# A change to a kernel

A Trainium2 kernel in raw Bass. Each change is traced through the code before it is run; then its result is given, and at the end why.

## The inputs

From the reference program:

~~~python
kernel_name = 'mk_metaformer_d2_conv_nchw96_09e4d5'
~~~

The reference program's inputs, by name, type and shape:

~~~text
x: float32 [2, 96, 256, 256]
L0_conv_qkv_w: float32 [288, 96]
L0_conv_qkv_b: float32 [288]
L0_conv_proj_w: float32 [96, 96]
L0_conv_proj_b: float32 [96]
L0_conv_rel_height: float32 [23, 16]
L0_conv_rel_width: float32 [23, 16]
L0_ffn_W1: float32 [384, 96]
L0_ffn_b1: float32 [384]
L0_ffn_W2: float32 [96, 384]
L0_ffn_b2: float32 [96]
L1_conv_f_w: float32 [96, 96]
L1_conv_f_b: float32 [96]
L1_conv_v_w: float32 [96, 96]
L1_conv_v_b: float32 [96]
L1_conv_proj_w: float32 [96, 96]
L1_conv_proj_b: float32 [96]
L1_conv_sim_alpha: float32 [1]
L1_conv_sim_beta: float32 [1]
L1_ffn_W1: float32 [384, 96]
L1_ffn_b1: float32 [384]
L1_ffn_W2: float32 [96, 384]
L1_ffn_b2: float32 [96]
~~~

## The kernel

This version passes the check below. Parts that the changes do not touch are left out, as marked.

~~~python
from collections import namedtuple
from contextlib import ExitStack
import numpy as np
import concourse.bass as bass
from concourse import mybir
ALU = mybir.AluOpType
ACT = mybir.ActivationFunctionType
AX = mybir.AxisListType
F32 = mybir.dt.float32
I32 = mybir.dt.int32
F16 = mybir.dt.float16
F8 = mybir.dt.float8e5
BATCH, C, SIDE = 2, 96, 256
# ... lines 14 to 21 left out
STRIPS = QS_ // WS
# ... lines 23 to 33 left out
TILES = NW // 2
HID = 4 * C
NK = HID // 128
E1, M1 = 4, 4
DC = C // E1
EM = E1 * M1
# ... lines 40 to 44 left out
N = QUADS * STRIPS
LAG_B = STRIPS + 2
LAG_C = 2 * STRIPS + 2
# ... lines 48 to 51 left out
        self.sem, self.count, self.lag = sem, count, lag
    def at(self, step, k):
        return step * self.count + (k + 1 - self.lag * self.count)
On = namedtuple("On", "ahead b1 b2 b c1 c2 c3 next_b next_c1 x2 reused")
def stage(n):
    return On(ahead=n + 1 < N, b1=n >= 1, b2=n >= 2, b=LAG_B <= n < LAG_B + N,
              c1=LAG_C <= n < LAG_C + N, c2=LAG_C < n <= LAG_C + N, c3=LAG_C + 1 < n <= LAG_C + N + 1,
              next_b=LAG_B <= n + 1 < LAG_B + N, next_c1=LAG_C <= n + 1 < LAG_C + N,
              x2=n + 2 < N, reused=n > LAG_B)
def build(nc, x, tok, consts, out, x2_kept, xn2_kept, sims_kept, top_xn, top_keys):
    with ExitStack() as ctx:
        def sb(name, shape, dt=F32):
            return ctx.enter_context(nc.sbuf_tensor(name, shape, dt))
        def signal(name, count, lag=0):
            return Signal(ctx.enter_context(nc.semaphore(name)), count, lag)
# ... lines 67 to 115 left out
        b2q = [sb(f"b2q{i}", [128, C], F16) for i in range(2)]
# ... lines 117 to 121 left out
        rs_b_chain = [sb(f"rn_{i}", [128, 32 + 12]) for i in range(4)]
        rs_x = sb("rs_x", [128, 12])
        rs_c_chain = [sb(f"rz_{i}", [128, TILES]) for i in range(4)]
        norm2 = sb("norm2", [128, 32])
        dots, cosines, sims, winners, ranks = (
            sb(name, [128, TILES * E1, M1]) for name in ("dots", "cosines", "sims", "winners", "ranks"))
# ... lines 128 to 130 left out
        mv_z = sb("mv_z", [128, TILES, 2])
# ... lines 132 to 135 left out
        y16c = sb("y16c", [128, 2, 4, C], F16)
# ... lines 137 to 146 left out
        headmask = sb("headmask", [C, E1, M1])
        order = sb("order", [128, TILES * E1, M1])
# ... lines 149 to 155 left out
        centre_b = sb("centre_b", [C, E1, M1])
        pooled_all = sb("pooled_all", [PROW, E1, M1])
        gathered = sb("gathered", [PROW, E1, M1])
# ... lines 159 to 162 left out
        agg = sb("agg", [C, E1, M1])
        mix_w = sb("mix_w", [128, 4, C])
        best = sb("best", [128, TILES * E1])
# ... lines 166 to 168 left out
        xc = [later[:, i * TILES * C:(i + 1) * TILES * C].rearrange("p (t c) -> p t c", c=C)
# ... lines 170 to 256 left out
        ft_flip = signal("ft_flip", 2, LAG_B)
        ft_ready = signal("ft_ready", 2, LAG_B)
        feat_ready = signal("feat_ready", 2, LAG_B)
        fsq_ready = signal("fsq_ready", 2, LAG_B)
        dots_ready = signal("dots_ready", 2, LAG_B)
        norm2_ready = signal("norm2_ready", 3, LAG_B)
        newton_n = signal("newton_n", 1, LAG_B)
        newton_d = signal("newton_d", 7, N - 1)
        cos_ready = signal("cos_ready", 1, LAG_B)
        exp_n_ready = signal("exp_n_ready", 1, LAG_B)
        best_step = signal("best_step", 7, LAG_B)
        simw_ready = signal("simw_ready", 1, LAG_B)
        simw_stored = semaphore("simw_stored")
        gather_ready = signal("gather_ready", 1, LAG_B)
        gather_added = signal("gather_added", 1, LAG_B)
        xc_loaded = semaphore("xc_loaded")
        simw_loaded = semaphore("simw_loaded")
        st_flip = signal("st_flip", 1, LAG_C)
        st_ready = signal("st_ready", 1, LAG_C)
# ... lines 276 to 282 stand in the diff
        zct_ready = signal("zct_ready", 2, LAG_C + 1)
        hc_ready = signal("hc_ready", 2 * NK, LAG_C + 1)
        hc_evac = signal("hc_evac", 2 * NK, LAG_C + 1)
        hc_biased = signal("hc_biased", 2 * NK, LAG_C + 1)
        hc_quant = signal("hc_quant", 2 * NK, LAG_C + 1)
        yc_ready = signal("yc_ready", 2, LAG_C + 2)
        yc_evac = signal("yc_evac", 2, LAG_C + 2)
        yc_biased = signal("yc_biased", 2, LAG_C + 2)
        xc_ready = signal("xc_ready", 2, LAG_C + 2)
        out_stored = semaphore("out_stored")
        centre_pe = signal("centre_pe", 3, 1)
        centre_dve = signal("centre_dve", 8, 1)
        newton_q = signal("newton_q", 8, 1)
        agg_pe = signal("agg_pe", 3, 2)
        agg_dve = signal("agg_dve", 5, 2)
        const_loaded = semaphore("const_loaded")
        layer1_loaded = semaphore("layer1_loaded")
        setup_dve = semaphore("setup_dve")
        gate = semaphore("gate")
# ... lines 302 to 308 left out
        def _(sp):
# ... lines 310 to 398 left out
            def store_sims(n):
                sp.wait_ge(simw_ready.sem, simw_ready.at(n, 1))
                sp.sem_inc(gate, 1)
                sp.dma_start(sims_kept[n - LAG_B, :, :], simw[:, :, :].rearrange("p t e -> p (t e)")
                             ).then_inc(simw_stored, 16)
            def load_b(n, par, reused):
# ... lines 405 to 407 left out
                sp.wait_ge(xn2_stored, (n - LAG_B) * 16 + 16)
                sp.sem_inc(gate, 1)
                sp.dma_start(xn2b[par].rearrange("p t c -> p (t c)"), xn2_kept[n - LAG_B, :, :]
# ... lines 411 to 418 left out
            def load_xc(n, par, reused):
# ... lines 420 to 424 left out
                sp.dma_start(xc[par].rearrange("p t c -> p (t c)"), x2_kept[n - LAG_C, :, :]
                             ).then_inc(xc_loaded, 16)
            def store_out(n, par):
                sp.wait_ge(xc_ready.sem, xc_ready.at(n, 2))
                sp.sem_inc(gate, 1)
                sp.dma_start(out[n - LAG_C - 2, :, :], xc[par].rearrange("p t c -> p (t c)")
                             ).then_inc(out_stored, 16)
            def strip(n, par, on, column=0):
# ... lines 433 to 437 left out
                if on.c3:
# ... lines 439 to 441 left out
                if on.c1:
                    load_xc(n, par, on.c3)
# ... lines 444 to 453 left out
            def drain(n, par, on):
                if on.c3:
                    store_out(n, par)
                if on.c1:
# ... lines 458 to 475 left out
            with sp.Fori(0, STRIPS - 1) as s:
                strip(s + 2, 0, stage(2))
            strip(LAG_B - 1, 1, stage(LAG_B - 1))
            for n in range(LAG_B, LAG_B + 2):
                strip(n, n % 2, stage(n))
            with sp.Fori(0, STRIPS // 2 - 3) as s:
                for par in range(2):
                    strip(2 * s + (LAG_B + 2 + par), par, stage(LAG_B + 2))
# ... lines 484 to 487 left out
            for j in range(2, STARTS + 1):
                first = max((j - 1) * COLUMN, LAG_C + 2)
                with sp.Fori(0, (j * COLUMN - 2 - first) // 2) as s:
# ... lines 491 to 500 left out
            with sp.Fori(0, STRIPS // 2) as s:
                for par in range(2):
                    drain(2 * s + (N + par), par, stage(N))
            for n in range(N + STRIPS, N + LAG_B):
                drain(n, n % 2, stage(n))
            with sp.Fori(0, STRIPS // 2 - 1) as s:
                for par in range(2):
                    drain(2 * s + (N + LAG_B + par), par, stage(N + LAG_B))
# ... lines 509 to 515 left out
        def _(pe):
# ... lines 517 to 538 left out
            def variance(n, c, on=None):
                if c == 0 and on and on.b:
                    pe.wait_ge(ft_ready.sem, ft_ready.at(n - 1, 2))
                elif c == 0 and on and on.b1:
# ... lines 543 to 549 left out
            def spread(n, c):
# ... lines 551 to 558 left out
                for j in range(4):
                    t = 4 * c + j
                    last = nc.tensor.transpose(work[spread_bank[c]][0:C, j * VT:(j + 1) * VT],
                                               rs_x[0:VT, t:t + 1].to_broadcast([VT, C]), ident[0:VT, 0:VT])
# ... lines 563 to 609 left out
            def attend(n, k, on):
# ... lines 611 to 629 left out
                def flip(p, e):
# ... lines 631 to 635 left out
                    if on.c3 and p == 1:
                        pe.wait_ge(yc_evac.sem, yc_evac.at(n, 1 + e))
# ... lines 638 to 641 left out
                    if on.c2 and p in (6, 7):
# ... lines 643 to 676 left out
                def flip_heads(b):
                    pe.wait_ge(heads_ready.sem, heads_ready.at(n, b + 1))
                    if b == 0:
# ... lines 680 to 685 left out
                        if on.c1:
# ... lines 687 to 705 left out
                for p in range(TILES):
                    if p + 1 < TILES:
                        scores(p + 1)
                    if p == 0:
                        if on.c3:
                            pe.wait_ge(hc_evac.sem, hc_evac.at(n - 1, 6))
                        if on.c2:
# ... lines 713 to 719 left out
                    if p == 2 and on.b:
                        for u in range(2):
# ... lines 722 to 724 left out
                            features(n, u)
                    if p == 3 and ahead:
                        variance(n + 1, 2, on)
                    if p == 4:
# ... lines 729 to 731 left out
                        if on.c2:
                            pe.wait_ge(zct_ready.sem, zct_ready.at(n, 2))
                        elif on.b:
                            pe.wait_ge(fsq_ready.sem, fsq_ready.at(n, 2))
                            pe.wait_ge(dots_ready.sem, dots_ready.at(n, 2))
# ... lines 737 to 753 left out
                    if p == 0:
                        if ahead:
                            mean(n + 1, 1)
                        if on.c3:
                            pe.wait_ge(exp_ready.sem, exp_ready.at(n, 2))
                            output_c(n, 0)
                            output_c(n, 1)
# ... lines 761 to 772 left out
                    if p == 3 and on.c2:
                        pe.wait_ge(fsq_ready.sem, fsq_ready.at(n, 2))
                        pe.wait_ge(dots_ready.sem, dots_ready.at(n, 2))
                        flip_zc(n, 0)
                        flip_zc(n, 1)
                    if p == 4 and on.c1:
                        if ahead:
                            pe.wait_ge(newton_x.sem, newton_x.at(n + 1, 1))
                        flip_sims(n, on)
# ... lines 782 to 798 left out
                    if on.c2 and p in (5, 6, 7):
                        pe.wait_ge(exp_ready.sem, exp_ready.at(n, 2 * p + 2))
                        hidden_c(n, 2 * p - 10)
                        hidden_c(n, 2 * p - 9)
# ... lines 803 to 807 left out
                if on.c1:
                    if on.c2:
# ... lines 810 to 816 left out
                if on.c1:
                    if on.c2:
# ... lines 819 to 869 left out
            def flip_features(n, u, par):
                if u == 0:
                    pe.wait_ge(b_loaded, (n - LAG_B) * 16 + 16)
# ... lines 873 to 878 left out
            def features(n, u):
                pe.wait_ge(ft_ready.sem, ft_ready.at(n, u + 1))
                for j in range(4):
                    last = mm(work[u][:, j * (C + EM):(j + 1) * (C + EM)], xn2_t[:, 4 * u + j, :],
                              wfa[:, :], start=True, stop=True)
                last.then_inc(feat_ready.sem, 1)
# ... lines 885 to 894 left out
            def flip_sims(n, on):
                pe.wait_ge(simw_loaded, (n - LAG_C) * 16 + 16)
                if on.b:
                    pe.wait_ge(ft_ready.sem, ft_ready.at(n, 2))
                for u in range(2):
                    last = nc.tensor.transpose(misc[:, u * 128:(u + 1) * 128],
                                               simw_c[:, 4 * u:4 * u + 4, :].rearrange("p t e -> p (t e)"),
                                               ident[:, :])
                last.then_inc(st_flip.sem, 1)
# ... lines 904 to 914 left out
            def hidden_c(n, i):
                u, k = i // NK, i % NK
                if k == 0:
                    pe.wait_ge(zct_ready.sem, zct_ready.at(n, u + 1))
                pe.wait_ge(hc_evac.sem, hc_evac.at(n, max(i - 1, 0)))
                pe.sem_inc(gate, 1)
                mm(hidden_bank[i % 2], w1q[1][:, k * 128:(k + 1) * 128], z8ct[:, u, :],
                   start=True, stop=True).then_inc(hc_ready.sem, 1)
            def output_c(n, u):
                pe.wait_ge(hc_quant.sem, hc_quant.at(n - 1, NK * (u + 1)))
                pe.sem_inc(gate, 1)
                for j in range(4):
                    for k in range(NK):
                        last = mm(fill[u][:, j * C:(j + 1) * C],
                                  h8c[:, k, u, j * 128:(j + 1) * 128], w2q[1][:, k, :],
                                  start=(k == 0), stop=(k == NK - 1))
                last.then_inc(yc_ready.sem, 1)
# ... lines 932 to 937 left out
                    flip_z(n, 1)
                    pe.wait_ge(zt_ready.sem, zt_ready.at(n, 2))
                    for i in range(2 * NK):
                        hidden(n, i)
                    output(n, 0)
                    output(n, 1)
                    pe.wait_ge(gather_added.sem, gather_added.at(n, 1))
                    pool(n - 1)
                    pool(n, SUMS + 2)
            def drain(n, k, on):
                if on.c3:
                    pe.wait_ge(hc_evac.sem, hc_evac.at(n, 0))
                    pe.wait_ge(y_evac.sem, y_evac.at(N, 0))
                    output_c(n, 0)
                    output_c(n, 1)
                if on.b:
                    pe.wait_ge(st_ready.sem, st_ready.at(n, 0))
# ... lines 955 to 980 stand in the diff
                    mix(n, 0, work)
                    mix(n, 1, work)
                if on.b:
                    gather(n, k % 2)
            def edge(r, n, centres, mixing, on):
                flat = gathered[:, :, :].rearrange("p e m -> p (e m)")
                if centres:
                    pe.wait_ge(centre_dve.sem, centre_dve.at(r, 1))
                if on.ahead:
                    pe.wait_ge(x1_ready.sem, x1_ready.at(n - 1, 2))
                    pe.wait_ge(q_stored.sem, q_stored.at(n, 6))
                else:
                    pe.wait_ge(st_ready.sem, st_ready.at(n, 0))
                    pe.wait_ge(mixed.sem, mixed.at(n, 0))
                if centres:
                    mm(misc[0:C, 0:M1], wft[:, :], pooled[:, :, :].rearrange("p a b -> p (a b)"),
                       start=True, stop=True).then_inc(centre_pe.sem, 1)
# ... lines 998 to 1047 left out
            with pe.Fori(3, 7) as r:
# ... lines 1049 to 1062 left out
        def _(act):
            run = nc.scalar.activation
            def setup():
                for sig in (squared, k_stored, v_stored, q_stored, exp_ready, heads_t_ready, zt_ready,
                            h_evac, h_quant, y_evac, ft_ready, fsq_ready, exp_n_ready, st_ready,
                            zct_ready, hc_evac, hc_quant, yc_evac):
# ... lines 1069 to 1074 left out
            def square(n, c):
                act.wait_ge(centred.sem, centred.at(n, c + 1))
                if c == 0:
# ... lines 1078 to 1080 left out
                    elif n > -2:
# ... lines 1082 to 1106 left out
            def attend(n, on):
# ... lines 1108 to 1114 left out
                for p in range(TILES):
# ... lines 1116 to 1140 left out
                    if p == 0:
                        if on.c3:
                            output_c(n, 0)
                            output_c(n, 1)
# ... lines 1145 to 1158 left out
                    if p == 3:
                        if on.c2:
                            store_zc(n, 0)
                            store_zc(n, 1)
# ... lines 1163 to 1167 left out
                    if p == 4:
# ... lines 1169 to 1171 left out
                        if on.c1:
# ... lines 1173 to 1179 left out
                    if on.c2 and p in (5, 6, 7):
                        hidden_c(n, 2 * p - 10)
                        hidden_c(n, 2 * p - 9)
                    if p == 6 and on.b:
                        similarity(n)
                    if on.c2 and p in (6, 7):
                        quantise_c(n, 2 * p - 12)
                        quantise_c(n, 2 * p - 11)
# ... lines 1188 to 1196 left out
                if on.c2:
                    quantise_c(n, 4)
                    quantise_c(n, 5)
# ... lines 1200 to 1235 left out
            def square_features(n, u):
                act.wait_ge(feat_ready.sem, feat_ready.at(n, u + 1))
                act.wait_ge(norm2_ready.sem, norm2_ready.at(n, 0))
                run(feat_sq[:, 4 * u:4 * u + 4, :],
                    work[u][:, 0:4 * (C + EM)].rearrange("p (t c) -> p t c", c=C + EM)[:, :, 0:C],
                    ACT.Square).then_inc(fsq_ready.sem, 1)
# ... lines 1242 to 1249 left out
            def store_zc(n, u):
                act.wait_ge(zct_flip.sem, zct_flip.at(n, u + 1))
                act.sem_inc(gate, 1)
                run(z8ct[:, u, :], work[u][0:C, :], ACT.Copy, saturate=False).then_inc(zct_ready.sem, 1)
            def hidden_c(n, i):
                act.wait_ge(hc_ready.sem, hc_ready.at(n, i + 1))
                act.wait_ge(hc_quant.sem, hc_quant.at(n, max(i - 3, 0)))
                run(h16c[:, i % 4, :], hidden_bank[i % 2], ACT.Copy).then_inc(hc_evac.sem, 1)
            def quantise_c(n, i):
                act.wait_ge(hc_biased.sem, hc_biased.at(n, i + 1))
                act.wait_ge(yc_ready.sem, yc_ready.at(n + 1, 0))
                act.sem_inc(gate, 1)
                run(h8c[:, i % NK, i // NK, :], h16c[:, i % 4, :], ACT.Copy, saturate=False
                    ).then_inc(hc_quant.sem, 1)
            def output_c(n, u):
                act.wait_ge(yc_ready.sem, yc_ready.at(n, u + 1))
                act.wait_ge(xc_ready.sem, xc_ready.at(n, 0))
                run(y16c[:, u, :, :], fill[u][:, 0:4 * C].rearrange("p (t c) -> p t c", c=C),
                    ACT.Copy).then_inc(yc_evac.sem, 1)
            def strip(n, on):
                attend(n, on)
                if not on.ahead:
                    ffn(n)
            def drain(n, on):
                if on.c3:
                    output_c(n, 0)
                    output_c(n, 1)
# ... lines 1277 to 1301 stand in the diff
                    square(n, c)
                for c in range(3):
                    store_keys(n, c)
            for i in range(6):
                store_queries(0, i)
            for n in range(2):
                strip(n, stage(n))
            with act.Fori(0, STRIPS) as s:
                strip(s + 2, stage(2))
            with act.Fori(0, STRIPS) as s:
                strip(s + LAG_B, stage(LAG_B))
            strip(LAG_C, stage(LAG_C))
            strip(LAG_C + 1, stage(LAG_C + 1))
            with act.Fori(0, N - 1 - (LAG_C + 2)) as s:
                strip(s + (LAG_C + 2), stage(LAG_C + 2))
            strip(N - 1, stage(N - 1))
            with act.Fori(0, LAG_B) as s:
                drain(s + N, stage(N))
            with act.Fori(0, LAG_C - LAG_B) as s:
                drain(s + (N + LAG_B), stage(N + LAG_B))
# ... lines 1322 to 1324 left out
        def _(dve):
            V = nc.vector
            def rsqrt_seed(chain, newton, parts, cols, at=0):
                v, y = (t[0:parts, at:at + cols] for t in (chain[0], chain[3]))
                V.tensor_scalar(y.bitcast(I32), v.bitcast(I32), -0.5, MAGIC, ALU.mult, ALU.add
                                ).then_inc(newton.sem, 1)
            def third_order(chain, step, parts, cols, newton, k, at=0):
# ... lines 1332 to 1337 left out
                V.scalar_tensor_tensor(a, b, -10.0 / 3.0, b, ALU.add, ALU.mult).then_inc(newton.sem, 1)
                dve.wait_ge(newton.sem, newton.at(step, k + 3))
                V.scalar_tensor_tensor(y, a, 5.0, y, ALU.add, ALU.mult).then_inc(newton.sem, 1)
            def second_order(chain, step, parts, cols, newton, k, finals, at=0):
# ... lines 1342 to 1347 left out
                for first, count, out_, done in finals:
                    V.scalar_tensor_tensor(out_, b[:, first:first + count], 1.5 * 0.375,
                                           y[:, first:first + count], ALU.add, ALU.mult
                                           ).then_inc(done.sem, 1)
            def rsqrt(chain, step, parts, cols, newton, base, finals, at=0):
                rsqrt_seed(chain, newton, parts, cols, at)
                third_order(chain, step, parts, cols, newton, base + 1, at)
                second_order(chain, step, parts, cols, newton, base + 5, finals, at)
            def cast_weights(layer):
# ... lines 1357 to 1362 left out
                V.tensor_copy(b2q[layer][:, :], b2e[:, :]).then_inc(setup_cast, 1)
                dve.wait_ge(setup_cast, 2 * layer + 2)
            def setup():
                for sig in (centred, newton_x, rstd_x, normed, max_ready, s_shifted, x1_ready,
                            sums_ready, heads_ready, ln1_bn, newton_c, ffn_bn, newton_f, rstd_f,
                            z_ready, h_biased, y_biased, x2_ready, dots_ready, norm2_ready, newton_n,
                            newton_d, cos_ready, best_step, simw_ready, gather_added, mixed, c_bn, newton_z, rstd_z, zc_ready,
                            hc_biased, yc_biased, xc_ready, centre_dve, newton_q, agg_dve):
# ... lines 1371 to 1377 left out
                for t in rs_b_chain:
# ... lines 1379 to 1385 left out
                V.tensor_copy(vrest[:, :, :, DH], vmask[:, None, :].to_broadcast([C, NW, NH]))
# ... lines 1387 to 1390 left out
            def centre_x(n, c):
                if c == 0:
                    if not isinstance(n, int) or n > 0:
                        dve.wait_ge(halo_ready.sem, halo_ready.at(n, 1))
                    elif n > -2:
# ... lines 1396 to 1401 left out
            def variance(n):
                dve.wait_ge(var_ready.sem, var_ready.at(n, 3))
                V.tensor_scalar(rs_b_chain[0][0:VT, 32:44], misc[0:VT, 0:12], 1e-6, None, ALU.add
# ... lines 1405 to 1410 left out
            def attend(n, on, par, slot):
                ahead, b1 = on.ahead, on.b1
                def normalise(b):
# ... lines 1414 to 1422 left out
                    V.tensor_tensor(heads_out[:, :, :, :].rearrange("p t i d -> p (t i) d"),
                                    groups[:, :, 0:DH],
                                    sums_inv[:, :, None].to_broadcast([128, 4 * NH, DH]), ALU.mult
                                    ).then_inc(heads_ready.sem, 1)
                def residual(b):
                    dve.wait_ge(proj_ready.sem, proj_ready.at(n, b + 1))
                    dve.wait_ge(res_loaded, n * 16 + 16)
                    V.tensor_tensor(x1[:, 4 * b:4 * b + 4, :], x_tok[:, 4 * b:4 * b + 4, :],
                                    misc[:, 0:4 * C].rearrange("p (t c) -> p t c", c=C), ALU.add
                                    ).then_inc(x1_ready.sem, 1)
                for p in range(TILES):
# ... lines 1434 to 1439 left out
                    V.tensor_tensor(shifted_r[:, p % 2, :, :].rearrange("p (e g) k -> p e g k", e=2),
                                    sc[:, :, :, MAIN:NKEY],
                                    maxes[:, p % 2, :, :, None].to_broadcast([128, 2, NG, REST]),
                                    ALU.subtract)
                    V.tensor_tensor(shifted[:, p % 2, :, :].rearrange("p (e g) k -> p e g k", e=2),
                                    sc[:, :, :, 0:MAIN],
                                    maxes[:, p % 2, :, :, None].to_broadcast([128, 2, NG, MAIN]),
                                    ALU.subtract).then_inc(s_shifted.sem, 1)
                    if p == 0:
                        if on.c2:
# ... lines 1450 to 1456 left out
                    if p == 1 and b1:
                        ffn_normalise(n - 1, 1, False, on.c2)
# ... lines 1459 to 1463 left out
                    if p == 2 and on.c3:
                        output_c(n, 0, par)
                        output_c(n, 1, par)
                    if p == 3:
# ... lines 1468 to 1470 left out
                        if on.c2:
                            normalise_c(n, 1 - par)
# ... lines 1473 to 1476 left out
                    if ahead and p == 4:
# ... lines 1478 to 1484 left out
                        rsqrt_seed(rs_b_chain, newton_x, parts, cols, at)
                        third_order(rs_b_chain, n + 1, parts, cols, newton_x, 2, at)
                    if p == 5:
                        if ahead:
                            at, parts, cols = (0, 128, 44) if on.b else (32, VT, 12)
                            finals = [(32 - at, 12, rs_x[0:parts, :], rstd_x)]
                            if on.b:
                                finals += [(0, 32, rs_b_chain[3][:, 0:32], newton_n)]
                            second_order(rs_b_chain, n + 1, parts, cols, newton_x, 6, finals, at)
                        elif on.b:
                            lone_root(n)
                        if on.b:
                            cosine(n)
# ... lines 1498 to 1505 left out
                    if p == 7:
# ... lines 1507 to 1509 left out
                        if on.c2:
                            hidden_c(n, 0)
                            hidden_c(n, 1)
# ... lines 1513 to 1515 left out
                        if on.c2:
                            hidden_c(n, 2)
                            hidden_c(n, 3)
# ... lines 1519 to 1526 left out
                if on.c2:
                    hidden_c(n, 4)
                    hidden_c(n, 5)
                if on.c1:
                    mix(n, 0, par, fill)
                if on.b:
                    best_of(n)
                if on.c1:
# ... lines 1535 to 1548 left out
            def ffn_normalise(n, u, with_stream, with_c=False):
                at, cols, base = (4 + TILES) * u, 4, 8 * u
                if with_c:
                    dve.wait_ge(c_bn.sem, c_bn.at(n + 1, 2))
                    V.tensor_scalar(rs_v[:, at + 4:at + 4 + TILES], mv_z[:, :, 1], 1e-5, None, ALU.add)
                dve.wait_ge(ffn_bn.sem, ffn_bn.at(n, 2 * u + 2))
                V.tensor_scalar(rs_v[:, at:at + 4], mv[:, 4 * u:4 * u + 4, 1], 1e-5, None, ALU.add
# ... lines 1556 to 1561 left out
                if with_c:
                    cols = 4 + TILES
                    finals += [(4, TILES, rs_c_chain[3][:, :], rstd_z)]
                rsqrt(rs_a_chain, n, 128, cols, newton_f, base + 1, finals, at)
# ... lines 1566 to 1575 left out
            def hidden(f, i):
                dve.wait_ge(h_evac.sem, h_evac.at(f, i + 1))
                V.tensor_scalar(h16[:, i % 4, :], h16[:, i % 4, :],
                                b1q[0][:, i % NK:i % NK + 1], 0.0, ALU.add, ALU.max
                                ).then_inc(h_biased.sem, 1)
            def output(f, u):
                dve.wait_ge(y_evac.sem, y_evac.at(f, u + 1))
                V.tensor_tensor(y16[:, u, :, :], y16[:, u, :, :],
                                b2q[0][:, None, :].to_broadcast([128, 4, C]), ALU.add
                                ).then_inc(y_biased.sem, 1)
                dve.wait_ge(y_biased.sem, y_biased.at(f, u + 1))
                V.tensor_tensor(x2[:, 4 * u:4 * u + 4, :], x1[:, 4 * u:4 * u + 4, :],
                                y16[:, u, :, :], ALU.add).then_inc(x2_ready.sem, 1)
# ... lines 1589 to 1593 left out
            def pool_stats(n):
# ... lines 1595 to 1600 left out
                V.tensor_scalar(rs_v[:, 4:4 + TILES], mv_c[:, :, 1], 1e-6, None, ALU.add)
                dve.wait_ge(xn2_ready.sem, xn2_ready.at(n, 0))
                V.tensor_copy(mr[:, :, 0], mv_c[:, :, 0])
            def strip(n, on, slot, par=0):
                attend(n, on, par, slot)
                if not on.ahead:
# ... lines 1607 to 1620 left out
                    rsqrt(rs_a_chain, 0, 128, TILES, last_root, 1, [(0, TILES, mr[:, :, 1], newton_c)], 4)
# ... lines 1622 to 1624 left out
            def compare(n, u):
                dve.wait_ge(feat_ready.sem, feat_ready.at(n, u + 1))
                dve.wait_ge(fsq_ready.sem, fsq_ready.at(n, u + 1))
                V.tensor_copy(dots[:, 16 * u:16 * u + 16, :].rearrange("p (t e) m -> p t (e m)", e=E1),
                              work[u][:, 0:4 * (C + EM)].rearrange("p (t c) -> p t c", c=C + EM)
                              [:, :, C:C + EM]).then_inc(dots_ready.sem, 1)
            def squares_sum(n, u):
                V.tensor_reduce(norm2[:, 16 * u:16 * u + 16],
                                feat_sq[:, 4 * u:4 * u + 4, :].rearrange("p t (e d) -> p (t e) d", d=DC),
                                AX.X, ALU.add).then_inc(norm2_ready.sem, 1)
            def lengths(n):
                dve.wait_ge(norm2_ready.sem, norm2_ready.at(n, 2))
                V.tensor_scalar(rs_b_chain[0][:, 0:32], norm2[:, :], 1e-24, None, ALU.max
                                ).then_inc(norm2_ready.sem, 1)
                dve.wait_ge(norm2_ready.sem, norm2_ready.at(n, 3))
            def lone_root(n):
                rsqrt(rs_b_chain, n, 128, TILES * E1, newton_d, 0,
                      [(0, TILES * E1, rs_b_chain[3][:, 0:32], newton_n)])
            def cosine(n):
                dve.wait_ge(newton_n.sem, newton_n.at(n, 1))
                V.tensor_tensor(cosines[:, :, :], dots[:, :, :],
                                rs_b_chain[3][:, 0:32, None].to_broadcast([128, TILES * E1, M1]), ALU.mult
                                ).then_inc(cos_ready.sem, 1)
            def best_of(n):
                def best_at():
                    return best[:, :, None].to_broadcast([128, TILES * E1, M1])
                dve.wait_ge(exp_n_ready.sem, exp_n_ready.at(n, 1))
                V.tensor_scalar(ranks[:, :, :], sims[:, :, :], 1.0, None, ALU.add).then_inc(best_step.sem, 1)
                dve.wait_ge(best_step.sem, best_step.at(n, 1))
                V.reciprocal(sims[:, :, :], ranks[:, :, :]).then_inc(best_step.sem, 1)
                dve.wait_ge(best_step.sem, best_step.at(n, 2))
                V.tensor_reduce(best[:, :], sims[:, :, :], AX.X, ALU.max).then_inc(best_step.sem, 1)
                dve.wait_ge(best_step.sem, best_step.at(n, 3))
                V.tensor_tensor(winners[:, :, :], sims[:, :, :], best_at(), ALU.is_equal
                                ).then_inc(best_step.sem, 1)
                dve.wait_ge(best_step.sem, best_step.at(n, 4))
                V.tensor_tensor(ranks[:, :, :], winners[:, :, :], order[:, :, :], ALU.mult
                                ).then_inc(best_step.sem, 1)
                dve.wait_ge(best_step.sem, best_step.at(n, 5))
                V.tensor_reduce(best[:, :], ranks[:, :, :], AX.X, ALU.max).then_inc(best_step.sem, 1)
                dve.wait_ge(best_step.sem, best_step.at(n, 6))
                V.tensor_tensor(winners[:, :, :], ranks[:, :, :], best_at(), ALU.is_equal
                                ).then_inc(best_step.sem, 1)
                dve.wait_ge(best_step.sem, best_step.at(n, 7))
                dve.wait_ge(simw_stored, (n - LAG_B) * 16 + 16)
                dve.wait_ge(gather_ready.sem, gather_ready.at(n, 0))
                V.tensor_tensor(simw[:, :, 0:EM], winners[:, :, :].rearrange("p (t e) m -> p t (e m)", e=E1),
                                sims[:, :, :].rearrange("p (t e) m -> p t (e m)", e=E1), ALU.mult
                                ).then_inc(simw_ready.sem, 1)
            def add_gathered(n):
                dve.wait_ge(gather_ready.sem, gather_ready.at(n, 1))
                V.tensor_tensor(sums_em[:, :], sums_em[:, :], pv[:, GATHERED:GATHERED + PROW], ALU.add
                                ).then_inc(gather_added.sem, 1)
            def mix(n, u, par, src):
                dve.wait_ge(mix_ready.sem, mix_ready.at(n, u + 1))
                dve.wait_ge(xc_loaded, (n - LAG_C) * 16 + 16)
                V.tensor_tensor(xc[par][:, 4 * u:4 * u + 4, :], xc[par][:, 4 * u:4 * u + 4, :],
                                src[u][:, 0:4 * C].rearrange("p (t c) -> p t c", c=C), ALU.add
                                ).then_inc(mixed.sem, 1)
            def stats_c(n, par):
                dve.wait_ge(mixed.sem, mixed.at(n - 1, 2))
                for t in range(TILES):
                    last = V.bn_stats(bn6_z[:, t, :], xc[par][:, t, :])
                last.then_inc(c_bn.sem, 1)
                dve.wait_ge(c_bn.sem, c_bn.at(n, 1))
                dve.sem_inc(gate, 1)
                for t in range(TILES):
                    last = V.bn_aggr(mv_z[:, t, :], bn6_z[:, t, :])
                last.then_inc(c_bn.sem, 1)
            def rsqrt_c(n):
                dve.wait_ge(c_bn.sem, c_bn.at(n, 2))
                V.tensor_scalar(rs_c_chain[0][:, :], mv_z[:, :, 1], 1e-5, None, ALU.add
                                ).then_inc(newton_z.sem, 1)
                dve.wait_ge(newton_z.sem, newton_z.at(n, 1))
                rsqrt(rs_c_chain, n, 128, TILES, newton_z, 1,
                      [(0, TILES, rs_c_chain[3][:, :], rstd_z)])
            def normalise_c(n, par):
                dve.wait_ge(rstd_z.sem, rstd_z.at(n, 1))
                dve.wait_ge(zct_flip.sem, zct_flip.at(n, 0))
                dve.sem_inc(gate, 1)
                for t in range(TILES):
                    last = V.tensor_scalar(z8c[:, t, :], xc[par][:, t, :], mv_z[:, t, 0:1],
                                           rs_c_chain[3][:, t:t + 1], ALU.subtract, ALU.mult, saturate=False)
                    if t % 4 == 3:
                        last.then_inc(zc_ready.sem, 1)
            def hidden_c(n, i):
                dve.wait_ge(hc_evac.sem, hc_evac.at(n, i + 1))
                V.tensor_scalar(h16c[:, i % 4, :], h16c[:, i % 4, :],
                                b1q[1][:, i % NK:i % NK + 1], 0.0, ALU.add, ALU.max
                                ).then_inc(hc_biased.sem, 1)
            def output_c(n, u, par):
                dve.wait_ge(yc_evac.sem, yc_evac.at(n, u + 1))
                V.tensor_tensor(y16c[:, u, :, :], y16c[:, u, :, :],
                                b2q[1][:, None, :].to_broadcast([128, 4, C]), ALU.add
                                ).then_inc(yc_biased.sem, 1)
                dve.wait_ge(yc_biased.sem, yc_biased.at(n, u + 1))
                V.tensor_tensor(xc[par][:, 4 * u:4 * u + 4, :], xc[par][:, 4 * u:4 * u + 4, :],
                                y16c[:, u, :, :], ALU.add).then_inc(xc_ready.sem, 1)
# ... lines 1723 to 1742 stand in the diff
                if on.c1:
# ... lines 1744 to 1752 stand in the diff
                    V.tensor_reduce(pooled[:, :, :], pool_parts[:, :, :].rearrange(
                        "p (r s) c -> p r c s", s=STRIPS // 2), AX.X, ALU.add).then_inc(centre_dve.sem, 1)
                if centres:
                    dve.wait_ge(centre_pe.sem, centre_pe.at(r, 1))
                    V.tensor_copy(centre[:, :], misc[0:C, 0:M1]).then_inc(centre_dve.sem, 1)
                    dve.wait_ge(centre_dve.sem, centre_dve.at(r, 2))
                    V.tensor_tensor(centre_sq[:, :], centre[:, :], centre[:, :], ALU.mult
                                    ).then_inc(centre_dve.sem, 1)
                if mixing:
                    dve.wait_ge(agg_pe.sem, agg_pe.at(r, 1))
                    V.memset(sums_em[:, :], 0.0)
                    V.tensor_tensor(gathered[:, :, :].rearrange("p e m -> p (e m)"),
                                    pooled_all[:, :, :].rearrange("p e m -> p (e m)"),
                                    work[0][0:PROW, 256:256 + EM], ALU.add).then_inc(agg_dve.sem, 1)
                    dve.wait_ge(agg_pe.sem, agg_pe.at(r, 2))
                    V.reciprocal(agg_r[:, :], work[0][0:C, 32:32 + EM]).then_inc(agg_dve.sem, 1)
                    dve.wait_ge(agg_dve.sem, agg_dve.at(r, 2))
# ... lines 1770 to 1772 left out
                    V.tensor_tensor(agg[:, :, :], agg_a[:, :].rearrange("p (e m) -> p e m", e=E1),
                                    headmask[:, :, :], ALU.mult).then_inc(agg_dve.sem, 1)
                if centres:
                    dve.wait_ge(centre_pe.sem, centre_pe.at(r, 2))
                    V.tensor_scalar(rs_b_chain[0][0:C, 0:M1], misc[0:C, 8:8 + M1], 1e-24, None, ALU.max
# ... lines 1778 to 1784 left out
                if centres:
                    dve.wait_ge(centre_dve.sem, centre_dve.at(r, 4))
                    root = rs_b_chain[3][0:C, 0:M1]
                    rsqrt(rs_b_chain, r, C, M1, newton_q, 0, [(0, M1, root, newton_q)])
# ... lines 1789 to 1792 left out
                    V.tensor_tensor(centre_b[:, :, :], headmask[:, :, :],
                                    centre_n[:, None, :].to_broadcast([C, E1, M1]), ALU.mult
# ... lines 1795 to 1797 left out
                    V.tensor_copy(pooled_all[:, :, :], pooled[:, :, :].rearrange(
                        "p (o a) b -> p o (a b)", o=1).to_broadcast([PROW, E1, M1])
# ... lines 1800 to 1803 left out
            for n in (-2, -1, 0):
# ... lines 1805 to 1808 left out
                rsqrt(rs_b_chain, n, VT, 12, newton_x, 1, [(0, 12, rs_x[0:VT, :], rstd_x)], 32)
# ... lines 1810 to 1815 left out
            edge(1, LAG_B, True, False)
            for k in range(STRIPS):
                strip(k + LAG_B, stage(LAG_B), k)
# ... lines 1819 to 1821 left out
            with dve.Fori(3, 7) as r:
# ... lines 1823 to 1831 left out
            with dve.Fori(0, STRIPS // 2) as s:
                for par in range(2):
                    drain(2 * s + (N + 2 + par), stage(N + 2), par)
            edge(9, N + LAG_B, False, True)
            with dve.Fori(0, STRIPS // 2) as s:
                for par in range(2):
                    drain(2 * s + (N + LAG_B + par), stage(N + LAG_B), par)
# ... lines 1839 to 1841 left out
        def _(pool):
            P = nc.gpsimd
# ... lines 1844 to 1847 left out
            def gather(n):
# ... lines 1849 to 1852 left out
                for r in range(2):
                    P.tensor_copy(xt[0:PROW, r, :, :, :],
# ... lines 1855 to 1859 left out
                for i in range(4):
                    for j in range(4):
                        w = 4 * i + j
                        last = P.tensor_copy(win_xn[:, w, :].rearrange("p (a b) -> p a b", b=KW),
# ... lines 1864 to 1867 left out
            def repeat_rest(n, i):
# ... lines 1869 to 1872 left out
                P.tensor_copy(win_rest[:, i % 2, :, :].rearrange("p w (i k) -> p w i k", i=NH),
                              win_xn[:, 4 * i:4 * i + 4, None, MAIN:NKEY].to_broadcast(
                                  [PROW, 4, NH, REST])).then_inc(rest_ready.sem, 1)
            def mask_values(n, i):
                pool.wait_ge(v_stored.sem, v_stored.at(n, 2 * i + 2))
                pool.sem_inc(gate, 1)
                P.tensor_tensor(vrest[:, 4 * i:4 * i + 4, :, 0:DH], vstage[:, i % 2, :, :, :],
                                vmask[:, None, :, None].to_broadcast([C, 4, NH, DH]), ALU.mult
                                ).then_inc(v_masked.sem, 1)
            def normalise_stream(n):
# ... lines 1883 to 1889 left out
                for t in range(TILES):
                    last = P.tensor_scalar(xn2[:, t, 0:C], x2[:, t, :], mr[:, t, 0:1], mr[:, t, 1:2],
# ... lines 1892 to 1895 left out
                by_half = xn2[:, :, :].rearrange("p (u a b) c -> p u a b c", u=2, a=2)
                P.tensor_tensor(xn2_half[:, :, :, :], by_half[:, :, 0], by_half[:, :, 1], ALU.add
                                ).then_inc(xn2_summed.sem, 1)
                pool.wait_ge(xn2_summed.sem, xn2_summed.at(n, 1))
                pool.sem_inc(gate, 1)
                P.tensor_tensor(xn2_sum[:, :, :], xn2_half[:, :, 0, :], xn2_half[:, :, 1, :], ALU.add
                                ).then_inc(xn2_summed.sem, 1)
            def keep_halo(n):
                pool.wait_ge(q_ready.sem, q_ready.at(n, 6))
                pool.sem_inc(gate, 1)
                pool.wait_ge(win_ready.sem, win_ready.at(n, 4))
                pool.sem_inc(gate, 1)
                P.tensor_copy(xn_flat[0:PROW, 0:TOP], xn_flat[0:PROW, NEW:STRIP]
                              ).then_inc(halo_ready.sem, 1)
                pool.wait_ge(k_loaded, n * (16 * NH) + 16 * NH)
                pool.sem_inc(gate, 1)
                P.tensor_copy(kst[0:C, 0:TOP], kst[0:C, NEW:STRIP]).then_inc(halo_ready.sem, 1)
# ... lines 1913 to 1918 stand in the diff
                if column:
                    take_top(column)
                elif on.ahead:
                    keep_halo(n)
                if on.b2:
                    normalise_stream(n - 2)
                mask_values(n, 1)
                repeat_rest(n, 3)
                mask_values(n, 2)
                mask_values(n, 3)
                if on.ahead:
                    gather(n + 1)
            setup()
            take_top(0)
            gather(0)
            strip(0, stage(0))
            strip(1, stage(1))
            strip(2, stage(2))
            for j in range(1, STARTS + 1):
                with pool.Fori(max((j - 1) * COLUMN, 3), j * COLUMN - 1) as n:
                    strip(n, stage(3))
                if j < STARTS:
                    strip(j * COLUMN - 1, stage(3), j)
# ... lines 1942 to 1947 stand in the diff
    big = np.zeros((BATCH, PROW, SIDE + 2 * HALO, SIDE + 2 * HALO), f)
    big[:, :C, HALO:-HALO, HALO:-HALO] = x
    big[:, C, HALO:-HALO, HALO:-HALO] = 1.0
    xs = np.empty((QUADS, STRIPS, PROW, WS, PADW), f)
    xq = np.empty((QUADS, C, QS_, QS_), f)
    for q in range(QUADS):
        b, c, r = q // 4, (q // 2) % 2, q % 2
        xq[q] = x[b, :, r * QS_:(r + 1) * QS_, c * QS_:(c + 1) * QS_]
        for t in range(STRIPS):
            top = r * QS_ + t * WS + 2 * HALO
            xs[q, t] = big[b, :, top:top + WS, c * QS_:c * QS_ + PADW]
    tops = np.empty((2, PROW, 2, 2 * HALO, PADW), f)
    for j in range(STARTS):
        b, c = j // FOLD, j % FOLD
        tops[j // 2, :, j % 2] = big[b, :, 0:2 * HALO, c * QS_:c * QS_ + PADW]
    strips = np.concatenate([tops.reshape(2, PROW, NEW), xs.reshape(N, PROW, NEW)], 0)
    w, bias = a["L0_conv_qkv_w"], a["L0_conv_qkv_b"]
# ... lines 1965 to 1974 left out
        at = ((h % 2) * NG + h // 2) * DH
        for par in range(2):
# ... lines 1977 to 2018 left out
    k["headmask"] = np.repeat((head[:, None] == np.arange(E1)[None]).astype(f)[:, :, None], M1, 2)
    k["order"] = np.broadcast_to(np.arange(M1, 0, -1).astype(f), (128, TILES * E1, M1))
# ... lines 2021 to 2053 left out
~~~

## The check

Each version is built for the chip and then run in the instruction-level simulator with its race detector on. The run must end, and the outputs must be finite and agree with the reference within bounds. A version can fail by a data race, a semaphore race, a deadlock, NaN or inf, wrong values, a read of memory that it has not written, or a refusal by the build. The simulator fills memory that was never written with NaN and refuses most reads of bytes that still belong to an earlier tile.

## Change 1, to the kernel above

~~~diff
--- before.py
+++ after.py
@@ -276,7 +276,7 @@
         mix_ready = signal("mix_ready", 2, LAG_C)
         mixed = signal("mixed", 2, LAG_C)
         c_bn = signal("c_bn", 2, LAG_C + 1)
-        newton_z = signal("newton_z", 8, N)
+        newton_z = signal("newton_z", 8, N + LAG_B)
         rstd_z = signal("rstd_z", 1, LAG_C + 1)
         zc_ready = signal("zc_ready", 2, LAG_C + 1)
         zct_flip = signal("zct_flip", 2, LAG_C + 1)
@@ -955,26 +955,22 @@
                     pe.wait_ge(zt_ready.sem, zt_ready.at(N, 0))
                     flip_features(n, 0, k % 2)
                     flip_features(n, 1, k % 2)
+                if on.c1:
+                    flip_sims(n, on)
                 if on.c2:
                     pe.wait_ge(mixed.sem, mixed.at(n, 0))
+                if on.b:
+                    features(n, 0)
+                    features(n, 1)
+                    pe.wait_ge(fsq_ready.sem, fsq_ready.at(n, 2))
+                    pe.wait_ge(dots_ready.sem, dots_ready.at(n, 2))
+                if on.c2:
                     flip_zc(n, 0)
                     flip_zc(n, 1)
                     if on.c3:
                         pe.wait_ge(yc_evac.sem, yc_evac.at(n, 2))
-                    for i in range(NK):
+                    for i in range(2 * NK):
                         hidden_c(n, i)
-                if on.c1:
-                    flip_sims(n, on)
-                if on.b:
-                    pe.wait_ge(zct_ready.sem, zct_ready.at(n, 2))
-                    features(n, 0)
-                    features(n, 1)
-                if on.c2:
-                    for i in range(NK, 2 * NK):
-                        hidden_c(n, i)
-                if on.b:
-                    pe.wait_ge(fsq_ready.sem, fsq_ready.at(n, 2))
-                    pe.wait_ge(dots_ready.sem, dots_ready.at(n, 2))
                 if on.c1:
                     if on.c2:
                         pe.wait_ge(zct_ready.sem, zct_ready.at(n, 2))
@@ -1277,25 +1273,22 @@
                 if on.b:
                     flip_features(n, 0)
                     flip_features(n, 1)
-                if on.c2:
-                    store_zc(n, 0)
-                    store_zc(n, 1)
-                    for i in range(NK):
-                        hidden_c(n, i)
-                        if i >= 1:
-                            quantise_c(n, i - 1)
                 if on.c1:
                     store_sims(n)
                 if on.b:
                     square_features(n, 0)
                     square_features(n, 1)
                 if on.c2:
-                    for i in range(NK, 2 * NK):
-                        hidden_c(n, i)
-                        quantise_c(n, i - 1)
-                    quantise_c(n, 2 * NK - 1)
+                    store_zc(n, 0)
+                    store_zc(n, 1)
                 if on.b:
                     similarity(n)
+                if on.c2:
+                    for i in range(2 * NK):
+                        hidden_c(n, i)
+                        if i >= 1:
+                            quantise_c(n, i - 1)
+                    quantise_c(n, 2 * NK - 1)
             setup()
             for n in (-2, -1, 0):
                 for c in range(3):
@@ -1723,20 +1716,28 @@
             def drain(n, on, par):
                 if on.c2:
                     stats_c(n, 1 - par)
-                    rsqrt_c(n)
-                    normalise_c(n, 1 - par)
-                if on.c3:
-                    output_c(n, 0, par)
-                    output_c(n, 1, par)
-                if on.c2:
-                    for i in range(NK):
-                        hidden_c(n, i)
                 if on.b:
                     compare(n, 0)
                     compare(n, 1)
                     squares_sum(n, 0)
                     squares_sum(n, 1)
+                    dve.wait_ge(c_bn.sem, c_bn.at(n, 2))
+                    V.tensor_scalar(rs_b_chain[0][:, 32:32 + TILES], mv_z[:, :, 1], 1e-5, None, ALU.add)
                     lengths(n)
+                    rsqrt(rs_b_chain, n, 128, 32 + TILES, newton_d, 0,
+                          [(0, TILES * E1, rs_b_chain[3][:, 0:32], newton_n),
+                           (32, TILES, rs_c_chain[3][:, :], rstd_z)])
+                elif on.c2:
+                    rsqrt_c(n)
+                if on.c2:
+                    normalise_c(n, 1 - par)
+                if on.b:
+                    cosine(n)
+                if on.c2:
+                    for i in range(NK):
+                        hidden_c(n, i)
+                if on.b:
+                    best_of(n)
                 if on.c2:
                     for i in range(NK, 2 * NK):
                         hidden_c(n, i)
@@ -1744,9 +1745,6 @@
                     mix(n, 0, par, work)
                     mix(n, 1, par, work)
                 if on.b:
-                    lone_root(n)
-                    cosine(n)
-                    best_of(n)
                     add_gathered(n)
             def edge(r, n, centres, mixing):
                 if centres:
@@ -1913,6 +1911,16 @@
             def take_top(j):
                 pool.wait_ge(top_loaded, 32 * j + 32)
                 pool.sem_inc(halo_ready.sem, 2)
+            def output_c(n, u, par):
+                pool.wait_ge(yc_evac.sem, yc_evac.at(n, u + 1))
+                pool.sem_inc(gate, 1)
+                P.tensor_tensor(y16c[:, u, :, :], y16c[:, u, :, :],
+                                b2q[1][:, None, :].to_broadcast([128, 4, C]), ALU.add
+                                ).then_inc(yc_biased.sem, 1)
+                pool.wait_ge(yc_biased.sem, yc_biased.at(n, u + 1))
+                pool.sem_inc(gate, 1)
+                P.tensor_tensor(xc[par][:, 4 * u:4 * u + 4, :], xc[par][:, 4 * u:4 * u + 4, :],
+                                y16c[:, u, :, :], ALU.add).then_inc(xc_ready.sem, 1)
             def strip(n, on, column=0):
                 mask_values(n, 0)
                 repeat_rest(n, 2)
@@ -1942,6 +1950,10 @@
             strip(N - 1, stage(N - 1))
             normalise_stream(N - 2)
             normalise_stream(N - 1)
+            with pool.Fori(0, (LAG_C + 2) // 2) as s:
+                for par in range(2):
+                    for u in range(2):
+                        output_c(2 * s + (N + par), u, par)
 def lay_out(a):
     f = np.float32
     x = a["x"]
~~~

### Trace

1. The hunks in order.
 - `newton_z`: its lag moves from N to N + LAG_B.
 - PE `drain`: `flip_sims` (misc) and `features` (work) move before `flip_zc` (work), and `hidden_c` becomes one run.
 - ACT `drain`: the matching order, with `similarity` before `hidden_c`.
 - DVE `drain`: `output_c` is gone. The features root and the layer-1 root are merged in `rs_b_chain`, columns 0:40, on `newton_d`. `best_of` sits between the two hidden halves.
 - DVE `drain` tail: `lone_root`, `cosine` and `best_of` leave.
 - Pool: a new `output_c` on y16c and xc, using `yc_biased` and `xc_ready`, and a loop of 18 pairs after `normalise_stream(N - 1)`.

2. Sizes. `norm2` has 32 = TILES·4 columns, so TILES = 8; with QS_ = 128, STRIPS = 16. Then N = 128, LAG_B = 18, LAG_C = 34, NK = 3. Drains run n = 128..163: b holds to 145, c1 to 161, c2 to 162, c3 to 163.

3. `newton_z`. `rsqrt_c` now runs only under `elif on.c2`, so n = 146..162. With lag 146, `at(146, 0)` is 1, the same base that every other lagged signal has at its first step. Per call there is one increment from the tensor_scalar plus seven from `rsqrt`, which is the declared 8. At n = 147 the base is 9. The lag fits the first use.

4. `newton_d`, lag 127, count 7. Strip 127 has no ahead and runs `lone_root` (7 increments). Drain 128 starts at base 8, and the merged `rsqrt(rs_b_chain, n, 128, 40, newton_d, 0, ...)` again gives seven, since its finals go to `newton_n` and `rstd_z`. Each final increments once, as `at(n, 1)` expects in `cosine` and `normalise_c`. Drain 145 is the last. Counts agree.

5. Do columns 32:40 fit and exist? `rs_b_chain` is `[128, 32 + 12]`, so 40 fits. They are written by the new `V.tensor_scalar(rs_b_chain[0][:, 32:32 + TILES], mv_z[:, :, 1], ...)` after `c_bn.at(n, 2)`, so both `bn_aggr` halves are in. That write has no increment of its own. The next DVE instruction, in `lengths`, increments `norm2_ready`, and `dve.wait_ge(norm2_ready.sem, norm2_ready.at(n, 3))` follows it. The Trainium skill's PSUM page calls the VectorE queue strict FIFO with updates firing on completion, so the wait on the later write covers the earlier one. The final for columns 32:40 writes `rs_c_chain[3]`, whose only reader, `normalise_c`, is on DVE behind `rstd_z`.

6. PE work banks. Could `features(n)` overwrite work still in use? From n = 129 on, `mixed.at(n, 0)` says that both DVE mixes of n-1 have read work; the zc evacuation of n-1 was awaited before that mix by `zct_ready.at(n, 2)` in its own drain. Could `flip_zc` overwrite features still being read? PE waits `fsq_ready.at(n, 2)` and `dots_ready.at(n, 2)` before it, covering ACT's Square and DVE's compare. `compare(n, u)` itself waits `fsq_ready.at(n, u + 1)`, so ACT and DVE do not read one bank together. `mix` then writes work after `zct_ready.at(n, 2)`.

7. The old order put `features` behind `zc_ready`, and so behind DVE's `edge`. Drain 130 follows an edge, with on.b true. Is wfa, or work, still touched by DVE when `features(130)` runs? `mixed.at(130, 0)` is older than the edge, so it does not order this. The PE half of `edge` is left out (998 to 1047). However, `flip_features` already ran right after the edge, ahead of any DVE signal, and `flip_sims` waiting on `ft_ready.at(n, 2)` before writing misc suggests that those transposes use misc, which the edge reads. That would need an edge-end wait on `centre_dve`. It is an inference; the deciding line is unseen.

8. misc. `flip_sims` waits `ft_ready.at(n, 2)`, so ACT's feature copies are out. The former misc reader, `store_sims(n - 1)`, is behind `st_ready.at(n, 0)` in the b branch. For n ≥ 146 the neighbouring wait sits in unseen mix lines. `store_sims(n)` on ACT precedes `store_zc(n, 0)`, and `hidden_c(n, 0)` needs `zct_ready`, so hidden banks do not run over it.

9. Circular waits at n = 128. ACT: output_c, flip_features, store_sims, square_features, store_zc, similarity, hidden. DVE: stats, compare, sums, root, normalise, cosine, hidden 0..2, best_of, hidden 3..5, mix, add_gathered. PE: output, flips, flip_sims, features, wait fsq/dots, flip_zc, hidden, mix, gather. `compare` needs features and squares, both ready without normalise. `store_zc` needs `flip_zc`, which needs `normalise_c`. `similarity` needs `cosine`, which precedes every DVE hidden. `best_of` needs only `similarity`, the preceding sims store and the preceding gather. ACT `hidden_c(4)` needs quant 1, from DVE hidden 0; quantise(3) needs DVE hidden 3, after best_of, which ACT no longer holds back. No cycle appears. PE `flip_sims` needs `simw_loaded`; it preceded features in the old queue too, so a load stuck behind `store_sims(n)` would have hung before.

10. hidden slots. h16c slot i % 4 is reused under `hc_quant.at(n, max(i - 3, 0))`: i = 4 needs 1, i = 5 needs 2. Hidden banks alternate under `hc_evac` count i - 1. Both remain in their functions. ACT's hidden/quantise sequence is as before, undivided.

11. Pool coverage: 2·s + (128 + par), s = 0..17, gives n = 128..163, exactly the c3 drains, and par = n % 2 matches the old DVE argument. Operands are SBUF y16c, b2q and xc, legal for GPSIMD. Each core reads its own partitions, and `yc_biased` is awaited between the two adds.

12. xc is now shared by DVE and Pool. Pool's write of tiles 4u..4u+3 of xc[par] follows `yc_evac.at(n, u + 1)`, hence PE `output_c(n, u)`, hence `hc_quant.at(n - 1, 3(u + 1))`, hence `zct_ready`, hence `zc_ready` for that half: `normalise_c(n - 1)` has read those tiles, and `mix(n - 2)` wrote them earlier. SP stores after `xc_ready.at(n, 2)`. Meanwhile DVE `stats_c(n, 1 - par)` is on the other buffer. The reload wait is unseen, but `mix(n)` waits `xc_loaded`.

13. Two engines increment `yc_biased` and `xc_ready`. Can DVE's step-127 increments mix with Pool's? Pool's first add waits ACT `output_c(128, 0)`, which waits `xc_ready.at(128, 0)`, that is, all DVE increments. Later ACT copies into y16c wait `xc_ready.at(n, 0)`, so the buffer is free. The handover is ordered.

14. Pool start. It reaches the loop only after `normalise_stream(127)`. SP's `store_out(128)` now waits on it, but PE's `pool(n, SUMS + 2)` before the drains already consumed that result, and the old store depended on it. No new cycle.

15. Forecast: nothing printed breaks. The riskiest new access is Pool's in-place add on xc[par], closed by `pe.wait_ge(hc_quant.sem, hc_quant.at(n - 1, NK * (u + 1)))`. The remaining doubt is a race of `features(130)` with the edge, which rests on unseen lines. A pass is expected.

Verdict before the run: it passes the check (chance of passing: 83 in 100).

### Result

The version passed the check. It also gave the right result on a Trainium2 chip.

## Why change 1 passed

A near version failed with a data race:

~~~text
RaceCondition: Single-core race (core 0)
READ(rn_0) without proper synchronization with prior op WRITE(rn_0) which is DVE instruction #20527, but this READ is only synchronized with DVE instructions through #20526.
Prior Instruction I-108907 : DVE TensorScalarPtr wait:S[c_bn]>=189 out=[dt.float32@rn_0_set+32:[[44, 128], [1, 8]]] in=[dt.float32@mv_z_set+1:[[16, 128], [2, 8]], 0.00001] op0=AluOpType.add reverse0=False op1=AluOpType.bypass reverse1=False apply_transpose=False is_tensor_scalar_addr=False is_scalar_tensor_tensor=False is_tensor_tensor_scan=False negate_second_output=False 
[cut]
~~~

From that version to this one:

~~~diff
--- before.py
+++ after.py
@@ -1722,7 +1722,7 @@
                     squares_sum(n, 0)
                     squares_sum(n, 1)
-                    lengths(n)
                     dve.wait_ge(c_bn.sem, c_bn.at(n, 2))
                     V.tensor_scalar(rs_b_chain[0][:, 32:32 + TILES], mv_z[:, :, 1], 1e-5, None, ALU.add)
+                    lengths(n)
                     rsqrt(rs_b_chain, n, 128, 32 + TILES, newton_d, 0,
                           [(0, TILES * E1, rs_b_chain[3][:, 0:32], newton_n),
~~~

The easiest place to break is the merged root in DVE `drain`. `V.tensor_scalar(rs_b_chain[0][:, 32:32 + TILES], mv_z[:, :, 1], 1e-5, None, ALU.add)` has no increment, yet `rsqrt(rs_b_chain, n, 128, 32 + TILES, ...)` reads columns 0:40 of that tile. `lengths(n)` between them keeps it right: its own write carries `.then_inc(norm2_ready.sem, 1)`, and it ends with `dve.wait_ge(norm2_ready.sem, norm2_ready.at(n, 3))`. VectorE's queue is strict FIFO and the update fires on completion (the Trainium skill's PSUM page), so this wait covers the earlier write.

The near version called `lengths(n)` first, so its wait came before the eps write. The message fits: the prior write is `rn_0_set+32`, eight columns, instruction #20527, while the read is synchronized only through #20526, likely the write in `lengths`. `S[c_bn]>=189` is `c_bn.at(128, 2)`, the first drain. The reader is cut from the message; it is likely `rsqrt_seed`.

The rule is the skill's vector-engine page: the DRAIN does not make a same-engine read after write safe. The checker applies it in the message. The near version on the chip: not run. The present version's right result on a chip is reported separately.

The trace in hindsight. The forecast was right. Step 5 decided it: it saw the missing increment and closed it with the `lengths` wait, the line the near version lacks in that place. Two false statements there. "Both `bn_aggr` halves": the two increments that `c_bn.at(n, 2)` counts are one from the `bn_stats` loop and one from the `bn_aggr` loop; the wait still covers all the aggregates. And "whose only reader, `normalise_c`". `rsqrt_c` also passes `rs_c_chain` to `rsqrt`, and `third_order` reads `y`, the same tile, at n = 146 to 162; all of it is on DVE.

Step 15 ranked Pool's add on `xc[par]` as riskiest; the near run puts the danger in `rs_b_chain`. Step 7's doubt about `features(130)` rested on an inference from left-out lines; the simulator met no race there. Steps 8 (the wait in `mix`), 12 (reload wait, and `flip_zc`'s body behind `zc_ready`) and 14 (what `pool` consumes) also lean on unseen lines.

To carry over. When two DVE chains are merged into one tile and a write carries no increment, check that a later DVE write's increment is awaited, or an explicit drain stands, between it and the first read; here, swapping the order of the eps write and `lengths` loses the cover.
